# Rework of the start-up phase: value demodulation split from the w/u demodulation, the fold matrix moved ahead of the demodulation rows, and the first-batch work on all engines reordered

A Trainium2 kernel in raw Bass, reviewed for correctness before it was run.

## The reference

~~~python
import numpy as np
import jax
import jax.numpy as jnp
def _softmax(x, axis=-1):
    return jax.nn.softmax(x, axis=axis)
def _gelu(x):
    return jax.nn.gelu(x, approximate=True)
def _silu(x):
    return jax.nn.silu(x)
def _sigmoid(x):
    return jax.nn.sigmoid(x)
def _layernorm(x, axis=-1, eps=1e-05):
    m = jnp.mean(x, axis=axis, keepdims=True)
    v = jnp.var(x, axis=axis, keepdims=True)
    return (x - m) / jnp.sqrt(v + eps)
def _scatter_add(tgt, idx, src, axis=0):
    return tgt.at[idx].add(src)
def _segment_sum(src, seg, n):
    return jax.ops.segment_sum(src, seg, n)
kernel_name = 'mk_adaln_ffn_d1_seqx_r4_5651e8'
def setup_inputs(seed: int=0):
    np.random.seed(seed)
    _w = jnp.asarray
    def _rec_inputs():
        import jax
        import jax.numpy as jnp
        _rk = jax.random.key(seed)
        x = 7.22e-05 + 1 * jax.random.normal(jax.random.fold_in(_rk, 1), (8, 512, 256), jnp.float32)
        _lenS = 512 - jax.random.randint(jax.random.fold_in(_rk, 7), (8,), 0, max(1, 512 // 4) + 1, jnp.int32)
        _lenS2 = 512 - jax.random.randint(jax.random.fold_in(_rk, 8), (8,), 0, max(1, 512 // 4) + 1, jnp.int32)
        cond_2048 = 0.997298 + 0.498944 * jax.random.normal(jax.random.fold_in(_rk, 11), (8, 512), jnp.float32)
        return (x, cond_2048)
    x, cond_2048 = _rec_inputs()
    def _L0_cond_setup():
        import jax, jax.numpy as jnp
        import numpy as np
        EPS_IN = 1e-05
        EPS_DM = 1e-08
        def _dcoef(weight, style):
            return jax.lax.rsqrt(jnp.einsum('oi,bi->bo', jnp.square(weight), jnp.square(style)) + EPS_DM)
        key = jax.random.key(seed)
        ks = jax.random.split(key, 7)
        B, S, H = (8, 256, 256)
        lim = 1.0 / np.sqrt(H)
        u = lambda k, shp: jax.random.uniform(k, shp, jnp.float32, -lim, lim)
        return {'x': jax.random.normal(ks[0], (B, S, H), jnp.float32), 'q_weight': u(ks[1], (H, H)), 'k_weight': u(ks[2], (H, H)), 'v_weight': u(ks[3], (H, H)), 'w_weight': u(ks[4], (H, H)), 'u_weight': u(ks[5], (H, H)), 'styles': jax.random.normal(ks[6], (B, 2 * H), jnp.float32) * 0.5 + 1.0, 'num_heads': 16}
    _L0_cond_all = _L0_cond_setup()
    _L0_cond_in = {k: v for k, v in _L0_cond_all.items() if k in ('q_weight', 'k_weight', 'v_weight', 'w_weight', 'u_weight')}
    del _L0_cond_all
    def _L0_ffn_setup():
        import jax, jax.numpy as jnp
        import numpy as np
        INT8_MAX = 127.0
        def _absmax_scale(x, axes):
            amax = jnp.max(jnp.abs(x), axis=axes, keepdims=True)
            return jnp.maximum(amax, 1e-12) / INT8_MAX
        key = jax.random.key(seed)
        k1, k2 = jax.random.split(key)
        lhs = jax.random.normal(k1, (4, 2048, 256), dtype=jnp.float32)
        rhs = jax.random.normal(k2, (256, 256), dtype=jnp.float32)
        return {'lhs': lhs, 'rhs': rhs}
    _L0_ffn_all = _L0_ffn_setup()
    _L0_ffn_in = {k: v for k, v in _L0_ffn_all.items() if k in ('rhs',)}
    del _L0_ffn_all
    return {'x': x, 'cond_2048': cond_2048, 'L0_cond_q_weight': _L0_cond_in['q_weight'], 'L0_cond_k_weight': _L0_cond_in['k_weight'], 'L0_cond_v_weight': _L0_cond_in['v_weight'], 'L0_cond_w_weight': _L0_cond_in['w_weight'], 'L0_cond_u_weight': _L0_cond_in['u_weight'], 'L0_ffn_rhs': _L0_ffn_in['rhs']}
def reference(x, cond_2048, L0_cond_q_weight, L0_cond_k_weight, L0_cond_v_weight, L0_cond_w_weight, L0_cond_u_weight, L0_ffn_rhs):
    import jax
    import jax.numpy as jnp
    def _L0_cond_ref(x, q_weight, k_weight, v_weight, w_weight, u_weight, styles, num_heads):
        import jax, jax.numpy as jnp
        import numpy as np
        EPS_IN = 1e-05
        EPS_DM = 1e-08
        def _dcoef(weight, style):
            return jax.lax.rsqrt(jnp.einsum('oi,bi->bo', jnp.square(weight), jnp.square(style)) + EPS_DM)
        B, S, H = x.shape
        nh = num_heads
        d = H // nh
        scale = jnp.asarray(d, x.dtype) ** (-0.5)
        s1 = styles[:, :H]
        s2 = styles[:, H:]
        x = x * s1[:, None, :]
        mu = jnp.mean(x, axis=-1, keepdims=True)
        var = jnp.mean(jnp.square(x - mu), axis=-1, keepdims=True)
        x = (x - mu) * jax.lax.rsqrt(var + EPS_IN)
        q_dc = _dcoef(q_weight, s1)
        k_dc = _dcoef(k_weight, s1)
        v_dc = _dcoef(v_weight, s1)
        w_dc = _dcoef(w_weight, s2)
        u_dc = _dcoef(u_weight, s2)
        def heads(t):
            return t.reshape(B, S, nh, d).transpose(0, 2, 1, 3)
        q = heads(jnp.einsum('bsh,oh->bso', x, q_weight) * q_dc[:, None, :])
        k = heads(jnp.einsum('bsh,oh->bso', x, k_weight) * k_dc[:, None, :])
        v_flat = jnp.einsum('bsh,oh->bso', x, v_weight) * v_dc[:, None, :] * s2[:, None, :]
        skip = v_flat
        v = heads(v_flat)
        attn = jnp.einsum('bhqd,bhkd->bhqk', q, k) * scale
        attn = jax.nn.softmax(attn, axis=-1)
        out = jnp.einsum('bhqk,bhkd->bhqd', attn, v).transpose(0, 2, 1, 3).reshape(B, S, H)
        out = jnp.einsum('bsh,oh->bso', out, w_weight) * w_dc[:, None, :]
        skip = jnp.einsum('bsh,oh->bso', skip, u_weight) * u_dc[:, None, :]
        return out + skip
    def _L0_ffn_ref(lhs, rhs):
        import jax, jax.numpy as jnp
        import numpy as np
        INT8_MAX = 127.0
        def _absmax_scale(x, axes):
            amax = jnp.max(jnp.abs(x), axis=axes, keepdims=True)
            return jnp.maximum(amax, 1e-12) / INT8_MAX
        lhs_scale = _absmax_scale(lhs, (2,))
        rhs_scale = _absmax_scale(rhs, (0,))
        q_lhs = jnp.clip(jnp.round(lhs / lhs_scale), -INT8_MAX, INT8_MAX).astype(jnp.int8)
        q_rhs = jnp.clip(jnp.round(rhs / rhs_scale), -INT8_MAX, INT8_MAX).astype(jnp.int8)
        acc = jax.lax.dot_general(q_lhs, q_rhs, (((2,), (0,)), ((), ())), preferred_element_type=jnp.int32)
        return acc.astype(jnp.float32) * lhs_scale * rhs_scale
    x = x + _L0_ffn_ref(_L0_cond_ref(x, L0_cond_q_weight, L0_cond_k_weight, L0_cond_v_weight, L0_cond_w_weight, L0_cond_u_weight, cond_2048, 16), L0_ffn_rhs)
    return x
_drawn_inputs = setup_inputs
def setup_inputs(seed=0):
    import zlib
    import numpy as np
    out = dict(_drawn_inputs(seed))
    spreads = {}
    factors = {}
    for name, (base, spread) in spreads.items():
        noise = np.random.default_rng([zlib.crc32(name.encode()), seed]).standard_normal(out[name].shape)
        drawn = base * np.exp(spread * noise) if base else spread * noise
        out[name] = jnp.asarray(drawn.astype(out[name].dtype))
    for name, factor in factors.items():
        out[name] = (out[name] * factor).astype(out[name].dtype)
    return out
~~~

## The kernel before

This version passed the check below.

Parts that the change does not touch are left out, as marked.

~~~python
from contextlib import ExitStack
import concourse.bass as bass
from concourse import mybir
F32 = mybir.dt.float32
F32R = mybir.dt.float32r
BF16 = mybir.dt.bfloat16
I32 = mybir.dt.int32
ALU = mybir.AluOpType
ACT = mybir.ActivationFunctionType
AX = mybir.AxisListType
P = 128
INT8_MAX = 127.0
MAGIC = 1.5 * 2.0 ** 23
EPS_NORM, EPS_DEMOD, EPS_AMAX = 1e-5, 1e-8, 1e-12
SAFE_SCORE = 60.0
Q_PARTS = (0, 0, 1)
K_PARTS = (0, 1, 0)
PART_PRODUCTS = ((0, 0), (0, 1), (1, 0))
WQ, WK, WV, WW, WU = range(5)
class Tally:
    def __init__(self):
        self.count = 0
# ... lines 23 to 51 left out
def adaln_ffn_kernel(nc, x, cond, wq, wk, wv, ww, wu, rhs, out):
    B, S, H = x.shape
    NH, D = 16, H // 16
    KT = S // P
    HC = H // P
    G = NH // 4
    HG = P // D
    NB = len(Q_PARTS)
    BIAS = NB * D
    ROWS = BIAS + 2
    HALF = P // 2
    NP = NH // 2
    GP = NP // HC
    DV = 32
    ROUNDS = G * KT
    UNITS = 2 * ROUNDS
    SUPER = ROUNDS // 2
    RING = 3
    NW = 3
    M_USES = NH * KT + 1
    STACK = 2 * 2 * NB * 16
    SHIFT = 2 * 2 * 16
    LANES = 4
    LANE_HALF = 2 * 2 * NB // LANES
    ORDER = [("cond", 0, 0), ("sums", 0, 0), ("xt", 0, 0), ("xt", 0, 1), ("sums", 0, 1), ("rows", 0, 0),
             ("rows", 0, 1), ("fold", 0, 0), ("row", 0, 0), ("row", 0, 1)]
    for t in range(B):
        for fill in step_fills(t, B - 1):
            ORDER += fill
    USE = {key: n for n, key in enumerate(ORDER)}
    assert len(USE) == len(ORDER)
    zero_dram = nc.dram_tensor("zero_dram", (2, NP, S), F32).ap()
    rows_dram = nc.dram_tensor("rows_dram", (B, 3, H), F32).ap()
    ctx = ExitStack()
    with ctx:
        def sb(name, shape, dt=F32):
            return ctx.enter_context(nc.sbuf_tensor(name, shape, dt))
        def sem(name):
            return ctx.enter_context(nc.semaphore(name))
# ... lines 91 to 141 left out
        HALF_S = S // 2
# ... lines 143 to 164 left out
        scores = ctx.enter_context(nc.psum_tensor("scores", [P, 4, S], F32))
        o_acc = ctx.enter_context(nc.psum_tensor("o_acc", [P, S], F32))
        work = ctx.enter_context(nc.psum_tensor("work", [P, NW, S], F32))
# ... lines 168 to 215 left out
        def _(sp):
            def load_x(a):
                sp.dma_start(x_sb[:, :, :], x[a].rearrange("(k p) h -> p k h", p=P)).then_inc(x_loaded, 16)
                sp.dma_start(rows[:, 0, :], cond[a, 0:H].partition_broadcast(P)).then_inc(style_loaded, 16)
            def load_rows(a):
                sp.dma_start(rows[:, 1:4, :], rows_dram[a].partition_broadcast(P)).then_inc(rows_loaded, 16)
            def load_residual(z):
                sp.dma_start(x_res[:, :, :], x[z].rearrange("(k p) h -> p k h", p=P)).then_inc(res_loaded, 16)
# ... lines 224 to 231 left out
            def load_stack(a, n, part):
                g, is_k = n // 2, n % 2
                stack, which = (k_stack, K_PARTS) if is_k else (q_stack, Q_PARTS)
                wait((hi_ready, low_ready)[part], a * 4 + (n + 1))
                for j in range(NB):
                    if which[j] == part:
                        for e in range(2):
                            rows_of = slice(e * HALF + j * D, e * HALF + (j + 1) * D)
                            done = stack_loaded[g]
                            if a > 0:
                                done = lane_loaded[issued.count % LANES]
                                if issued.count >= LANES:
                                    wait(done, 16 * (issued.count // LANES))
                                issued.count += 1
                            sp.dma_start(stack[rows_of, a % 2, g * GP:(g + 1) * GP, :].bitcast(F32),
                                         parts[e * HALF:(e + 1) * HALF, n, part, :].bitcast(F32)).then_inc(done, 16)
            def load_shift(a):
                wait(flag_ready, a + 1)
# ... lines 250 to 263 left out
            sp.dma_start(x_sb[:, 0:2, :], first[:, 0:2, :]).then_inc(first_x[0], 16)
            sp.dma_start(rows[:, 0, :], cond[0, 0:H].partition_broadcast(P)).then_inc(style_loaded, 16)
            sp.dma_start(x_sb[:, 2:4, :], first[:, 2:4, :]).then_inc(first_x[1], 16)
            sp.wait_ge(w_loaded[WK], 16)
# ... lines 268 to 288 left out
            for t in range(B):
# ... lines 290 to 296 left out
                if a < B:
# ... lines 298 to 302 left out
                    if a + 1 < B:
                        wait(work_ready, USE[("xt", a, 1)] + 1)
                        load_x(a + 1)
                    for n in range(4):
# ... lines 307 to 322 left out
        def _(pool):
            nc.gpsimd.memset(ident[:, :], 0.0).then_inc(pool_setup, 1)
            pool.wait_ge(pool_setup, 1)
            nc.gpsimd.affine_select(out=ident[:, :], in_=ident[:, :], compare_op=ALU.not_equal, fill=1.0, base=0,
                                    pattern=[[-1, P]], channel_multiplier=1).then_inc(const_ready, 1)
            nc.gpsimd.memset(half[:, :], -0.5).then_inc(pool_setup, 1)
            nc.gpsimd.memset(ones[:, :], 1.0).then_inc(const_ready, 1)
            nc.gpsimd.memset(zero_rows, 0.0).then_inc(pool_setup, 1)
            pool.wait_ge(const_ready, 1)
            nc.gpsimd.tensor_copy(ident_b[:, :], ident[:, :]).then_inc(unit_ready, 1)
            nc.gpsimd.memset(first_batch[:, :], 0.0).then_inc(pool_setup, 1)
            pool.wait_ge(pool_setup, 4)
            nc.gpsimd.memset(first_batch[0:1, :], 1.0).then_inc(pool_setup, 1)
            nc.gpsimd.memset(k_stack[:, 0, :, :].bitcast(F32), 1.0).then_inc(k_cleared, 1)
            pool.wait_ge(pool_setup, 5)
            nc.gpsimd.dma_start(zero_dram.rearrange("j h t -> (j h) t"), zero_rows).then_inc(zero_stored, 16)
            nc.gpsimd.memset(v_aug[:, :, :, :], 1.0).then_inc(pool_setup, 1)
            pool.wait_ge(pool_setup, 6)
            def inverse_root(a):
                pool.wait_ge(var_ready, a + 1)
                nc.gpsimd.tensor_tensor(rstd[:, :], var_eps[:, :], half[:, :].broadcast_to([P, KT]), ALU.pow
                                        ).then_inc(rstd_ready, 1)
            def demodulation():
                some = slice(2 * HC, 5 * HC)
                root, square = demod[:, some, :], demod_t[:, some, :]
                v_demod = demod[:, WV * HC:(WV + 1) * HC, :]
                v_cols = cols[:, :, 2:4].rearrange("p b c -> p c b")
                pool.wait_ge(inverse_ready, 1)
                nc.gpsimd.tensor_tensor(square, root, root, ALU.mult).then_inc(demod_step, 1)
                pool.wait_ge(demod_step, 1)
                nc.gpsimd.tensor_tensor(square, square, demod_sum[:, some, :], ALU.mult).then_inc(demod_step, 1)
                pool.wait_ge(demod_step, 2)
                nc.gpsimd.tensor_scalar(square, square, -0.5, 1.5, ALU.mult, ALU.add).then_inc(demod_step, 1)
                pool.wait_ge(demod_step, 3)
                nc.gpsimd.tensor_tensor(root, root, square, ALU.mult).then_inc(demod_step, 1)
                pool.wait_ge(demod_step, 4)
                nc.gpsimd.tensor_tensor(v_demod, v_demod, cond_t[:, HC:2 * HC, :], ALU.mult).then_inc(demod_ready, 1)
                pool.wait_ge(demod_ready, 1)
                nc.gpsimd.tensor_copy(v_cols, v_demod).then_inc(demod_step, 1)
                pool.wait_ge(demod_step, 5)
            def scale_values(a):
                for c in range(HC):
                    last = nc.gpsimd.tensor_scalar(wv_scaled[:, c, :], wv_nat[:, c, :], cols[:, a, 2 + c:3 + c],
                                                   None, ALU.mult)
                last.then_inc(wvs_ready, 1)
            def demodulate_output(b):
                if b == 0:
                    pool.wait_ge(first_rows, 1)
                else:
                    pool.wait_ge(rows_loaded, b * 16)
                for c in range(HC):
                    last = nc.gpsimd.tensor_tensor(w_demod[:, b % 2, c, :], ww_t[:, c, :], rows[:, 2, :], ALU.mult)
                last.then_inc(wd_ready, 1)
            def square(a, n):
                pool.wait_ge(hi_ready, a * 4 + (n + 1))
                nc.gpsimd.tensor_tensor(squares[:, n, :], parts[:, n, 0, :], parts[:, n, 0, :], ALU.mult
                                        ).then_inc(squares_ready, 1)
            def add_residual(z):
                pool.wait_ge(res_loaded, z * 16 + 16)
                for i in range(1 if z == B - 1 else 2):
                    two = slice(2 * i, 2 * i + 2)
                    pool.wait_ge(res_ready, z * 2 + (i + 1))
                    nc.gpsimd.tensor_tensor(res[:, two, :], res[:, two, :], x_res[:, two, :], ALU.add
                                            ).then_inc(res_added, 1)
            def store(z):
                pool.wait_ge(res_added, z * 2 + 2)
                pool.sem_inc(spare, 1)
                nc.gpsimd.dma_start(out[z].rearrange("(k p) h -> p k h", p=P), res[:, :, :]).then_inc(pool_stored, 16)
            inverse_root(0)
            square(0, 0)
            square(0, 1)
            demodulation()
            pool.wait_ge(w_loaded[WV], 16)
            scale_values(0)
            inverse_root(1)
            nc.gpsimd.memset(k_stack[:, 1, :, :].bitcast(F32), 1.0).then_inc(k_cleared, 1)
            nc.gpsimd.memset(q_stack[:, 1, :, :].bitcast(F32), 0.0).then_inc(q_cleared[1], 1)
            pool.wait_ge(ww_ready, 1)
            for t in range(B):
                a, y = t + 1, t - 2
                if y >= 0:
                    pool.wait_ge(work_ready, USE[("y", y, 1)] + 1)
                demodulate_output(t)
                if a < B:
                    pool.wait_ge(fold_ready, a)
                    pool.sem_inc(spare, 1)
                    scale_values(a)
                    if a + 1 < B:
                        inverse_root(a + 1)
                    for n in range(4):
# ... lines 413 to 420 left out
        def _(act):
            act.dma_start(cond_nat, cond[:, :]).then_inc(cond_loaded, 16)
            for m, w in ((WQ, wq), (WK, wk)):
                act.dma_start(w_nat[m], w.rearrange("(c p) i -> p c i", p=P)).then_inc(w_loaded[m], 16)
            act.wait_ge(const_ready, 2)
            nc.scalar.activation(table[:, :], ones[:, 0:1], ACT.Sqrt)
            def squared(m):
                act.wait_ge(weight_ready, m + 1)
                nc.scalar.activation(w_sq[:, m, :, :], first_bank(m).rearrange("p (c o) -> p c o", c=HC), ACT.Square
                                     ).then_inc(w_sq_ready, 1)
            def rounded(m, dst, done):
                nc.scalar.activation(dst, first_bank(m).rearrange("p (c o) -> p c o", c=HC), ACT.Copy).then_inc(done, 1)
            def roots(chunks, done):
                act.wait_ge(demod_summed, done)
                nc.scalar.activation(demod[:, chunks, :], demod_sum[:, chunks, :], ACT.Sqrt).then_inc(root_ready, 1)
            def first_features(c):
                use = USE[("xt", 0, c)]
                act.wait_ge(work_ready, use + 1)
                nc.scalar.activation(x_t[:, 0, c, :], work[:, use % NW, :], ACT.Copy).then_inc(first_hi, 1)
            squared(WQ)
            squared(WK)
            rounded(WQ, qk_w[:, 0, WQ, :, :], split_hi)
            rounded(WK, qk_w[:, 0, WK, :, :], split_hi)
            roots(slice(0, 2 * HC), 1)
            squared(WV)
            squared(WW)
            squared(WU)
            rounded(WV, vs_w[:, 0, :, 0:H], split_hi)
            first_features(0)
            first_features(1)
            rounded(WU, wu_t[:, :, :], wu_ready)
            rounded(WW, ww_t[:, :, :], ww_ready)
            def high_part(a, n):
                if a == 0:
                    bank = scores[:, n, :]
                    act.wait_ge(first_ready, n + 1)
                    if n == 0:
                        act.wait_ge(cols_ready, 1)
                else:
                    use = USE[("k" if n % 2 else "q", a, n // 2)]
                    bank = work[:, use % NW, :]
                    act.wait_ge(work_ready, use + 1)
                    wait_stack(act, a - 1, n // 2)
                scale = cols[:, a, n // 2:n // 2 + 1] if n % 2 == 0 else 1.0
                nc.scalar.activation(parts[:, n, 0, :], bank, ACT.Copy, scale=scale).then_inc(hi_ready, 1)
            def load_first_keys(n, j):
                for e in range(2):
# ... lines 468 to 470 left out
            def exponentials(r):
                for u in (2 * r, 2 * r + 1):
                    act.wait_ge(st_ready, u + 1)
                    if u % 2 == 0 and r >= RING:
                        act.wait_ge(pv_done, r - RING + 1)
                    pair = 2 * (u % 2)
                    nc.scalar.activation(probs[:, r % RING, pair:pair + 2, :], scores[:, pair:pair + 2, :],
                                         ACT.Exp).then_inc(exp_done, 1)
            def save_first(pair):
                act.wait_ge(pv_done, KT * (2 * pair + 1))
                if pair > 0:
                    act.wait_ge(o_normed, pair)
                nc.scalar.activation(o_raw[:, :], o_acc[:, :], ACT.Copy, scale=in_half[:, 0:1])
                nc.scalar.activation(den[:, :], o_acc[:, :], ACT.Copy, scale=in_half[:, 1:2]).then_inc(o_saved, 1)
            high_part(0, 0)
            high_part(0, 1)
            act.wait_ge(hi_ready, 2)
            act.wait_ge(k_cleared, 1)
            act.sem_inc(spare, 1)
            load_first_keys(1, 0)
            roots(slice(2 * HC, 5 * HC), 2)
            load_first_keys(1, 2)
            high_part(0, 2)
            high_part(0, 3)
            for n in range(2):
                use = USE[("rows", 0, n)]
                act.wait_ge(work_ready, use + 1)
                ms = slice(0, 2) if n == 0 else slice(2, 3)
                nc.scalar.activation(demod_rows[:, ms, :], work[0:B, use % NW, 0:(2 - n) * H].rearrange(
                    "b (m o) -> b m o", m=2 - n), ACT.Copy).then_inc(demod_rows_ready, 1)
                act.wait_ge(demod_rows_ready, n + 1)
                act.sem_inc(work_freed, 1)
            use = USE[("fold", 0, 0)]
            act.wait_ge(work_ready, use + 1)
            nc.scalar.activation(vs_w[:, 0, :, H:2 * H], work[:, use % NW, :].rearrange("p (c o) -> p c o", c=HC), ACT.Copy
                                 ).then_inc(first_hi, 1)
            nc.scalar.activation(table[:, :], ones[:, 0:1], ACT.Exp)
            act.wait_ge(zero_stored, 16)
            act.wait_ge(half_ready, 1)
            act.sem_inc(spare, 1)
            for t in range(B):
                a = t + 1
                for i in range(SUPER):
                    exponentials(t * ROUNDS + 2 * i)
                    if i in (2, 6):
                        save_first(2 * t + i // 4)
                    exponentials(t * ROUNDS + 2 * i + 1)
                    if a < B:
# ... lines 519 to 524 left out
            for i in range(2):
                act.wait_ge(integers_t, i + 1)
                nc.scalar.activation(y_qt[:, :, 2 * i * P:2 * (i + 1) * P],
                                     scores[:, 2 + i, :].rearrange("p (c t) -> p c t", c=HC), ACT.Copy, bias=-MAGIC
                                     ).then_inc(yqt_ready, 1)
        @block.vector
        def _(dve):
            chain, taken = Tally(), Tally()
            def link(instruction):
                instruction.then_inc(dve_step, 1)
                chain.count += 1
                dve.wait_ge(dve_step, chain.count)
            def ready(*key):
                use = USE[key]
                assert use == taken.count, key
                taken.count += 1
                dve.wait_ge(work_ready, use + 1)
                return work[:, use % NW, :]
            def split(hi, lo, value):
                link(nc.vector.tensor_copy(hi, value))
                link(nc.vector.tensor_tensor(lo, value, hi, ALU.subtract))
            def modulate(a):
                dve.wait_ge(x_loaded, a * 16)
                dve.wait_ge(style_loaded, a * 16 + 16)
                link(nc.vector.tensor_tensor(x_sb[:, :, :], x_sb[:, :, :],
                                             rows[:, 0, :].unsqueeze(1).broadcast_to([P, KT, H]), ALU.mult))
            def measure():
                for k in range(KT):
                    last = nc.vector.bn_stats(stats[:, k, :], x_sb[:, k, :])
# ... lines 554 to 557 left out
                link(last)
                nc.vector.tensor_scalar(var_eps[:, :], mv[:, :, 1], EPS_NORM, None, ALU.add).then_inc(var_ready, 1)
            def normalise_x(a):
                dve.wait_ge(rstd_ready, a + 1)
# ... lines 562 to 565 left out
            def features(a, c):
                split(x_t[:, 0, c, :], x_t[:, 1, c, :], ready("xt", a, c))
                dve.sem_inc(work_freed, 1)
                dve.sem_inc(xt_ready, 1)
            def low_part(a, n):
                g = n // 2
                bank = scores[:, n, :] if a == 0 else ready("k" if n % 2 else "q", a, g)
                dve.wait_ge(hi_ready, a * 4 + (n + 1))
                if n % 2:
                    nc.vector.tensor_tensor(parts[:, n, 1, :], bank, parts[:, n, 0, :], ALU.subtract
                                            ).then_inc(low_ready, 1)
                else:
                    nc.vector.scalar_tensor_tensor(parts[:, n, 1, :], bank, cols[:, a, g:g + 1],
                                                   parts[:, n, 0, :], ALU.mult, ALU.subtract
                                                   ).then_inc(low_ready, 1)
                if a > 0:
                    dve.wait_ge(low_ready, a * 4 + (n + 1))
                    dve.sem_inc(work_freed, 1)
            def skip_matrix(a):
                bank = ready("fold", a, 0).rearrange("p (c o) -> p c o", c=HC)
                split(vs_w[:, 0, :, H:2 * H], vs_w[:, 1, :, H:2 * H], bank)
# ... lines 587 to 754 left out
            dve.sem_inc(work_freed, 1)
            nc.vector.tensor_tensor(cond_sq[:, :, :], cond_t[:, :, :], cond_t[:, :, :], ALU.mult).then_inc(cond_ready, 1)
            def rest(m, hi, lo, done):
                dve.wait_ge(split_hi, done)
                nc.vector.tensor_tensor(lo, first_bank(m).rearrange("p (c o) -> p c o", c=HC), hi, ALU.subtract
                                        ).then_inc(split_done, 1)
            def sums(i, chunks):
                n = chunks.stop - chunks.start
                link(nc.vector.tensor_scalar(demod_sum[:, chunks, :],
                                             ready("sums", 0, i)[:, 0:n * B].rearrange("p (c b) -> p c b", b=B),
                                             EPS_DEMOD, None, ALU.add))
                dve.sem_inc(work_freed, 1)
                dve.sem_inc(demod_summed, 1)
            qk_chunks, other_chunks = slice(0, 2 * HC), slice(2 * HC, 5 * HC)
            dve.wait_ge(style_loaded, 16)
            for i in range(2):
                two = slice(2 * i, 2 * i + 2)
                dve.wait_ge(first_x[i], 16)
                link(nc.vector.tensor_tensor(x_sb[:, two, :], x_sb[:, two, :],
                                             rows[:, 0, :].unsqueeze(1).broadcast_to([P, 2, H]), ALU.mult))
                for k in (2 * i, 2 * i + 1):
                    last = nc.vector.bn_stats(stats[:, k, :], x_sb[:, k, :])
            link(last)
            for k in range(KT):
                last = nc.vector.bn_aggr(mv[:, k, :], stats[:, k, :])
            link(last)
            nc.vector.tensor_scalar(var_eps[:, :], mv[:, :, 1], EPS_NORM, None, ALU.add).then_inc(var_ready, 1)
            sums(0, qk_chunks)
            rest(WQ, qk_w[:, 0, WQ, :, :], qk_w[:, 1, WQ, :, :], 1)
            normalise_x(0)
            root, square = demod[:, qk_chunks, :], demod_t[:, qk_chunks, :]
            dve.wait_ge(root_ready, 1)
            link(nc.vector.reciprocal(root, root))
            link(nc.vector.tensor_tensor(square, root, root, ALU.mult))
            link(nc.vector.tensor_tensor(square, square, demod_sum[:, qk_chunks, :], ALU.mult))
            link(nc.vector.tensor_scalar(square, square, -0.5, 1.5, ALU.mult, ALU.add))
            link(nc.vector.tensor_tensor(root, root, square, ALU.mult))
            nc.vector.scalar_tensor_tensor(cols[:, :, 0:2].rearrange("p b c -> p c b"), demod[:, 0:HC, :], float(D) ** -0.5,
                                           demod[:, HC:2 * HC, :], ALU.mult, ALU.mult).then_inc(cols_ready, 1)
            for c in range(HC):
                bank = ready("xt", 0, c)
                dve.wait_ge(first_hi, c + 1)
                link(nc.vector.tensor_tensor(x_t[:, 1, c, :], bank, x_t[:, 0, c, :], ALU.subtract))
                dve.sem_inc(work_freed, 1)
                dve.sem_inc(xt_ready, 1)
            rest(WK, qk_w[:, 0, WK, :, :], qk_w[:, 1, WK, :, :], 2)
            rest(WV, vs_w[:, 0, :, 0:H], vs_w[:, 1, :, 0:H], 3)
            dve.wait_ge(cols_ready, 1)
            low_part(0, 0)
            low_part(0, 1)
            modulate(1)
            sums(1, other_chunks)
            dve.wait_ge(root_ready, 2)
            nc.vector.reciprocal(demod[:, other_chunks, :], demod[:, other_chunks, :]).then_inc(inverse_ready, 1)
            measure()
            with nc.allow_low_precision("only for the bound of the scores"):
                for n in (2, 3):
                    dve.wait_ge(hi_ready, n + 1)
                    nc.vector.tensor_tensor(squares[:, n, :], parts[:, n, 0, :], parts[:, n, 0, :], ALU.mult
                                            ).then_inc(squares_ready, 1)
            low_part(0, 2)
            low_part(0, 3)
            taken.count += 2
            largest_norms(0)
            bank = ready("fold", 0, 0).rearrange("p (c o) -> p c o", c=HC)
            dve.wait_ge(first_hi, HC + 1)
            link(nc.vector.tensor_tensor(vs_w[:, 1, :, H:2 * H], bank, vs_w[:, 0, :, H:2 * H], ALU.subtract))
            dve.sem_inc(work_freed, 1)
            dve.sem_inc(fold_ready, 1)
            bound_flag(0)
            link(nc.vector.tensor_copy(rows[:, 1:3, :], ready("row", 0, 0).rearrange("p (m o) -> p m o", m=2)))
            dve.sem_inc(work_freed, 1)
            link(nc.vector.tensor_copy(rows[:, 3, :], ready("row", 0, 1)[:, 0:H]))
            dve.sem_inc(work_freed, 1)
            dve.sem_inc(first_rows, 1)
            v_and_skip(0, 0)
            row_shift(0)
            for t in range(B):
                a, z, y = t + 1, t - 1, t - 2
                if t == 0:
                    v_and_skip(t, 1)
                    normalise_x(1)
                    v_and_skip(t, 2)
                else:
                    add_second(2 * z + 1)
                    v_and_skip(t, 1)
                    invert(2 * z + 1)
                    v_and_skip(t, 2)
                    normalise(2 * z + 1)
# ... lines 844 to 910 left out
            dve.wait_ge(res_loaded, 16 * B)
            nc.vector.tensor_tensor(res[:, 2:4, :], res[:, 2:4, :], x_res[:, 2:4, :], ALU.add).then_inc(last_added, 1)
        @block.tensor
        def _(pe):
            def transpose(dst, src, rows=P):
                return nc.tensor.transpose(dst, src, ident[0:rows, 0:rows])
            def claim(*key):
                use = USE[key]
                if use >= NW:
                    pe.wait_ge(work_freed, use - NW + 1)
                return work[:, use % NW, :]
            def scores_of(r):
                t, g, kt = r // ROUNDS, r % ROUNDS // KT, r % KT
                if r % ROUNDS == 0 and t >= 2:
                    pe.wait_ge(zero_loaded[t % 2], t // 2 * 32)
                if r % (ROUNDS // HC) == 0:
                    wait_stack(pe, t, r % ROUNDS // (ROUNDS // HC))
                for u in (2 * r, 2 * r + 1):
                    if u >= 2:
                        pe.wait_ge(exp_done, u - 1)
                    head = 4 * (g // 2) + 2 * (u % 2) + g % 2
                    for e in range(2):
                        top = e * HALF
                        last = nc.tensor.matmul(scores[:, 2 * (u % 2) + e, :],
                                                k_stack[top:top + ROWS, t % 2, head, kt * P:(kt + 1) * P],
                                                q_stack[top:top + ROWS, t % 2, head, :], start=True, stop=True)
# ... lines 937 to 948 left out
            def x_transposed(a, c):
# ... lines 950 to 952 left out
                for k in range(KT):
                    last = transpose(bank[:, k * P:(k + 1) * P], x_sb[:, k, c * P:(c + 1) * P])
                last.then_inc(work_ready, 1)
            def projected(kind, a, g):
                if kind == "q" and g == 0:
# ... lines 958 to 969 left out
                for n, (lhs, right) in enumerate(operands):
                    last = nc.tensor.matmul(bank, lhs, right, start=(n == 0), stop=(n == len(operands) - 1))
                last.then_inc(done, 1)
            def skip_matrix(a):
                pe.wait_ge(wvs_ready, a + 1)
                if a == 0:
                    pe.wait_ge(wu_ready, 1)
                bank = claim("fold", a, 0)
                for hc in range(HC):
                    for c in range(HC):
                        last = nc.tensor.matmul(bank[:, hc * H:(hc + 1) * H], wv_scaled[:, c, hc * P:(hc + 1) * P],
                                                wu_t[:, c, :], start=(c == 0), stop=(c == HC - 1))
                last.then_inc(work_ready, 1)
            def values(b, k):
                if k == 0:
# ... lines 985 to 988 left out
                for n, (lhs, right) in enumerate(operands):
                    last = nc.tensor.matmul(bank, lhs, right, start=(n == 0), stop=(n == len(operands) - 1))
                last.then_inc(work_ready, 1)
            def norms(a):
                pe.wait_ge(squares_ready, a * 4 + 4)
                bank = norms_bank(0) if a == 0 else claim("norms", a, 0)
# ... lines 995 to 997 left out
                last.then_inc(norms_summed, 1)
            def norms_transposed(a):
                pe.wait_ge(norms_ready, a + 1)
                transpose(norms_bank(a)[0:1, 0:P], norm_max[:, :]).then_inc(first_norms if a == 0 else work_ready, 1)
            def row_maxima(a, uses_done):
                pe.wait_ge(flag_ready, a + 1)
# ... lines 1004 to 1007 left out
                with pe.Else():
# ... lines 1009 to 1011 left out
                    for k in range(KT):
                        for h in range(NH):
                            n = k * NH + h
                            if n >= NW:
                                pe.wait_ge(m_freed, a * M_USES + (n - NW + 1))
                            rows_of = slice(h // NP * HALF, h // NP * HALF + BIAS)
                            nc.tensor.matmul(work[:, n % NW, :], q_stack[rows_of, a % 2, h % NP, k * P:(k + 1) * P],
# ... lines 1019 to 1026 left out
                pe.nop()
            def transpose_pair(bank, src, i, done):
                for c in range(HC):
                    for k in range(2):
                        last = transpose(bank[:, (2 * c + k) * P:(2 * c + k + 1) * P],
                                         src[:, 2 * i + k, c * P:(c + 1) * P])
                last.then_inc(done, 1)
            def output(z, i):
                pe.wait_ge(o_normed, 2 * z + 2)
# ... lines 1036 to 1038 left out
                for k in range(2):
                    tok = slice((2 * i + k) * P, (2 * i + k + 1) * P)
                    for c in range(HC):
                        last = nc.tensor.matmul(bank[:, k * H:(k + 1) * H], o_n[:, c, tok], w_demod[:, z % 2, c, :],
                                                start=(c == 0), stop=(c == HC - 1))
                last.then_inc(work_ready, 1)
            def last_output(z, i, c):
                if c == 0:
# ... lines 1047 to 1090 left out
            def right_integers():
                pe.wait_ge(rhs_ready, 1)
                bank = claim("rhs", 0, 1)
                for c in range(HC):
                    for kc in range(HC):
                        last = transpose(bank[:, kc * H + c * P:kc * H + (c + 1) * P],
                                         rhs_t[:, c, kc * P:(kc + 1) * P])
                last.then_inc(work_ready, 1)
            def right_scales():
                bank = claim("rhs", 0, 2)
                for c in range(HC):
                    last = nc.tensor.matmul(bank[:, c * P:(c + 1) * P], ones[:, :], rhs_diag[:, c, :],
                                            start=True, stop=True)
                last.then_inc(work_ready, 1)
            def fill(t, i):
                a, z, y = t + 1, t - 1, t - 2
# ... lines 1107 to 1167 left out
            def rows_of_first():
                pe.wait_ge(demod_rows_ready, 2)
                bank = claim("row", 0, 0)
                nc.tensor.matmul(bank[:, :], first_batch[:, :], demod_rows[:, 0:2, :].rearrange("b m o -> b (m o)"),
                                 start=True, stop=True).then_inc(work_ready, 1)
                bank = claim("row", 0, 1)
                nc.tensor.matmul(bank[:, 0:H], first_batch[:, :], demod_rows[:, 2, :],
                                 start=True, stop=True).then_inc(work_ready, 1)
            def keep_clock(bank, n):
                for _ in range(n):
                    nc.tensor.matmul(bank[:, 0:P], ones[:, :], ident[:, :], start=True, stop=True)
# ... lines 1179 to 1182 left out
            for c in range(2 * HC):
                last = transpose(bank[:, c * B:(c + 1) * B], cond_nat[:, c * P:(c + 1) * P], rows=B)
            last.then_inc(work_ready, 1)
            keep_clock(work[:, NW - 1, :], 8)
            def transposed(m):
# ... lines 1188 to 1194 left out
                last.then_inc(weight_ready, 1)
            def summed(bank, m, at):
                pe.wait_ge(w_sq_ready, m + 1)
                style = 0 if m <= WV else HC
# ... lines 1199 to 1204 left out
            transposed(WQ)
            transposed(WK)
            pe.wait_ge(cond_ready, 1)
            bank = claim("sums", 0, 0)
            summed(bank, WQ, 0)
            summed(bank, WK, 1).then_inc(work_ready, 1)
            transposed(WV)
            transposed(WW)
            transposed(WU)
            x_transposed(0, 0)
            x_transposed(0, 1)
            bank = claim("sums", 0, 1)
            keep_clock(bank, 6)
            projected("q", 0, 0)
            projected("k", 0, 0)
            summed(bank, WV, 0)
            summed(bank, WW, 1)
            summed(bank, WU, 2).then_inc(work_ready, 1)
            projected("q", 0, 1)
            projected("k", 0, 1)
            pe.wait_ge(demod_ready, 1)
            for n, ms in enumerate(((WV, WW), (WU,))):
                bank = claim("rows", 0, n)
                for i, m in enumerate(ms):
                    for g in range(HC):
                        last = transpose(bank[0:B, i * H + g * P:i * H + (g + 1) * P], demod[:, m * HC + g, :])
                last.then_inc(work_ready, 1)
            skip_matrix(0)
            norms(0)
            rows_of_first()
            norms_transposed(0)
            values(0, 0)
            row_maxima(0, USE[("v", 0, 0)] + 1)
            for t in range(B):
                for i in range(SUPER):
                    r = t * ROUNDS + 2 * i
                    scores_of(r)
                    if r == 0:
                        values(0, 1)
                    if r > 0:
                        values_of(r - 2)
                        values_of(r - 1)
                    if i == 5 and t < B - 1:
# ... lines 1248 to 1265 left out
_INS = ['x', 'cond_2048', 'L0_cond_q_weight', 'L0_cond_k_weight', 'L0_cond_v_weight', 'L0_cond_w_weight',
        'L0_cond_u_weight', 'L0_ffn_rhs']
def kernel(**inputs):
# ... lines 1269 to 1274 left out
    for name in _INS:
        a = _np.ascontiguousarray(inputs[name])
        arrays[f"in_{name}_dram"] = a
        args.append(nc.dram_tensor(f"in_{name}_dram", a.shape, _mybir.dt.from_np(a.dtype), kind="ExternalInput").ap())
    shape = inputs['x'].shape
    o = nc.dram_tensor("out_0_dram", shape, _mybir.dt.float32, kind="ExternalOutput").ap()
# ... lines 1281 to 1284 left out
~~~

## The change

The change shortens the path to the first attention scores. The value weights get their own sums, square root and Newton step, so `wv_scaled` and the fold matrix no longer wait for the demodulation of `ww` and `wu`. The fold then takes its `work` bank before the two `rows` transposes. `low_part(0, 3)`, `measure()` and `inverse_root(1)` move off the critical path, and a wait on `low_ready` in `scores_of(0)` protects the score banks.

~~~diff
--- before.py
+++ after.py
@@ -72,10 +72,10 @@
     STACK = 2 * 2 * NB * 16
     SHIFT = 2 * 2 * 16
     LANES = 4
     LANE_HALF = 2 * 2 * NB // LANES
-    ORDER = [("cond", 0, 0), ("sums", 0, 0), ("xt", 0, 0), ("xt", 0, 1), ("sums", 0, 1), ("rows", 0, 0),
-             ("rows", 0, 1), ("fold", 0, 0), ("row", 0, 0), ("row", 0, 1)]
+    ORDER = [("cond", 0, 0), ("sums", 0, 0), ("xt", 0, 0), ("xt", 0, 1), ("sums", 0, 1), ("sums", 0, 2),
+             ("fold", 0, 0), ("rows", 0, 0), ("rows", 0, 1), ("row", 0, 0), ("row", 0, 1)]
     for t in range(B):
         for fill in step_fills(t, B - 1):
             ORDER += fill
     USE = {key: n for n, key in enumerate(ORDER)}
@@ -341,26 +341,32 @@
             def inverse_root(a):
                 pool.wait_ge(var_ready, a + 1)
                 nc.gpsimd.tensor_tensor(rstd[:, :], var_eps[:, :], half[:, :].broadcast_to([P, KT]), ALU.pow
                                         ).then_inc(rstd_ready, 1)
-            def demodulation():
-                some = slice(2 * HC, 5 * HC)
-                root, square = demod[:, some, :], demod_t[:, some, :]
+            newton = Tally()
+            def newton_step(chunks, done):
+                root, square = demod[:, chunks, :], demod_t[:, chunks, :]
+                pool.wait_ge(inverse_ready, done)
+                nc.gpsimd.tensor_tensor(square, root, root, ALU.mult).then_inc(demod_step, 1)
+                pool.wait_ge(demod_step, newton.count + 1)
+                nc.gpsimd.tensor_tensor(square, square, demod_sum[:, chunks, :], ALU.mult).then_inc(demod_step, 1)
+                pool.wait_ge(demod_step, newton.count + 2)
+                nc.gpsimd.tensor_scalar(square, square, -0.5, 1.5, ALU.mult, ALU.add).then_inc(demod_step, 1)
+                pool.wait_ge(demod_step, newton.count + 3)
+                nc.gpsimd.tensor_tensor(root, root, square, ALU.mult).then_inc(demod_step, 1)
+                pool.wait_ge(demod_step, newton.count + 4)
+                newton.count += 4
+            def value_demodulation():
                 v_demod = demod[:, WV * HC:(WV + 1) * HC, :]
-                v_cols = cols[:, :, 2:4].rearrange("p b c -> p c b")
-                pool.wait_ge(inverse_ready, 1)
-                nc.gpsimd.tensor_tensor(square, root, root, ALU.mult).then_inc(demod_step, 1)
-                pool.wait_ge(demod_step, 1)
-                nc.gpsimd.tensor_tensor(square, square, demod_sum[:, some, :], ALU.mult).then_inc(demod_step, 1)
-                pool.wait_ge(demod_step, 2)
-                nc.gpsimd.tensor_scalar(square, square, -0.5, 1.5, ALU.mult, ALU.add).then_inc(demod_step, 1)
-                pool.wait_ge(demod_step, 3)
-                nc.gpsimd.tensor_tensor(root, root, square, ALU.mult).then_inc(demod_step, 1)
-                pool.wait_ge(demod_step, 4)
-                nc.gpsimd.tensor_tensor(v_demod, v_demod, cond_t[:, HC:2 * HC, :], ALU.mult).then_inc(demod_ready, 1)
-                pool.wait_ge(demod_ready, 1)
-                nc.gpsimd.tensor_copy(v_cols, v_demod).then_inc(demod_step, 1)
-                pool.wait_ge(demod_step, 5)
+                newton_step(slice(2 * HC, 3 * HC), 1)
+                nc.gpsimd.tensor_tensor(v_demod, v_demod, cond_t[:, HC:2 * HC, :], ALU.mult).then_inc(demod_step, 1)
+                pool.wait_ge(demod_step, newton.count + 1)
+                nc.gpsimd.tensor_copy(cols[:, :, 2:4].rearrange("p b c -> p c b"), v_demod).then_inc(demod_step, 1)
+                pool.wait_ge(demod_step, newton.count + 2)
+                newton.count += 2
+            def other_demodulation():
+                newton_step(slice(3 * HC, 5 * HC), 2)
+                pool.sem_inc(demod_ready, 1)
             def scale_values(a):
                 for c in range(HC):
                     last = nc.gpsimd.tensor_scalar(wv_scaled[:, c, :], wv_nat[:, c, :], cols[:, a, 2 + c:3 + c],
                                                    None, ALU.mult)
@@ -388,16 +394,17 @@
                 pool.wait_ge(res_added, z * 2 + 2)
                 pool.sem_inc(spare, 1)
                 nc.gpsimd.dma_start(out[z].rearrange("(k p) h -> p k h", p=P), res[:, :, :]).then_inc(pool_stored, 16)
             inverse_root(0)
+            value_demodulation()
             square(0, 0)
             square(0, 1)
-            demodulation()
             pool.wait_ge(w_loaded[WV], 16)
             scale_values(0)
-            inverse_root(1)
+            other_demodulation()
             nc.gpsimd.memset(k_stack[:, 1, :, :].bitcast(F32), 1.0).then_inc(k_cleared, 1)
             nc.gpsimd.memset(q_stack[:, 1, :, :].bitcast(F32), 0.0).then_inc(q_cleared[1], 1)
+            inverse_root(1)
             pool.wait_ge(ww_ready, 1)
             for t in range(B):
                 a, y = t + 1, t - 2
                 if y >= 0:
@@ -449,8 +456,9 @@
             first_features(0)
             first_features(1)
             rounded(WU, wu_t[:, :, :], wu_ready)
             rounded(WW, ww_t[:, :, :], ww_ready)
+            roots(slice(2 * HC, 3 * HC), 2)
             def high_part(a, n):
                 if a == 0:
                     bank = scores[:, n, :]
                     act.wait_ge(first_ready, n + 1)
@@ -487,24 +495,24 @@
             act.wait_ge(hi_ready, 2)
             act.wait_ge(k_cleared, 1)
             act.sem_inc(spare, 1)
             load_first_keys(1, 0)
-            roots(slice(2 * HC, 5 * HC), 2)
             load_first_keys(1, 2)
+            roots(slice(3 * HC, 5 * HC), 3)
             high_part(0, 2)
             high_part(0, 3)
+            use = USE[("fold", 0, 0)]
+            act.wait_ge(work_ready, use + 1)
+            nc.scalar.activation(vs_w[:, 0, :, H:2 * H], work[:, use % NW, :].rearrange("p (c o) -> p c o", c=HC), ACT.Copy
+                                 ).then_inc(first_hi, 1)
             for n in range(2):
                 use = USE[("rows", 0, n)]
                 act.wait_ge(work_ready, use + 1)
                 ms = slice(0, 2) if n == 0 else slice(2, 3)
                 nc.scalar.activation(demod_rows[:, ms, :], work[0:B, use % NW, 0:(2 - n) * H].rearrange(
                     "b (m o) -> b m o", m=2 - n), ACT.Copy).then_inc(demod_rows_ready, 1)
                 act.wait_ge(demod_rows_ready, n + 1)
                 act.sem_inc(work_freed, 1)
-            use = USE[("fold", 0, 0)]
-            act.wait_ge(work_ready, use + 1)
-            nc.scalar.activation(vs_w[:, 0, :, H:2 * H], work[:, use % NW, :].rearrange("p (c o) -> p c o", c=HC), ACT.Copy
-                                 ).then_inc(first_hi, 1)
             nc.scalar.activation(table[:, :], ones[:, 0:1], ACT.Exp)
             act.wait_ge(zero_stored, 16)
             act.wait_ge(half_ready, 1)
             act.sem_inc(spare, 1)
@@ -764,9 +772,9 @@
                                              ready("sums", 0, i)[:, 0:n * B].rearrange("p (c b) -> p c b", b=B),
                                              EPS_DEMOD, None, ALU.add))
                 dve.sem_inc(work_freed, 1)
                 dve.sem_inc(demod_summed, 1)
-            qk_chunks, other_chunks = slice(0, 2 * HC), slice(2 * HC, 5 * HC)
+            qk_chunks, v_chunks, other_chunks = slice(0, 2 * HC), slice(2 * HC, 3 * HC), slice(3 * HC, 5 * HC)
             dve.wait_ge(style_loaded, 16)
             for i in range(2):
                 two = slice(2 * i, 2 * i + 2)
                 dve.wait_ge(first_x[i], 16)
@@ -797,38 +805,41 @@
                 link(nc.vector.tensor_tensor(x_t[:, 1, c, :], bank, x_t[:, 0, c, :], ALU.subtract))
                 dve.sem_inc(work_freed, 1)
                 dve.sem_inc(xt_ready, 1)
             rest(WK, qk_w[:, 0, WK, :, :], qk_w[:, 1, WK, :, :], 2)
+            sums(1, v_chunks)
             rest(WV, vs_w[:, 0, :, 0:H], vs_w[:, 1, :, 0:H], 3)
+            dve.wait_ge(root_ready, 2)
+            nc.vector.reciprocal(demod[:, v_chunks, :], demod[:, v_chunks, :]).then_inc(inverse_ready, 1)
             dve.wait_ge(cols_ready, 1)
             low_part(0, 0)
             low_part(0, 1)
             modulate(1)
-            sums(1, other_chunks)
-            dve.wait_ge(root_ready, 2)
+            sums(2, other_chunks)
+            dve.wait_ge(root_ready, 3)
             nc.vector.reciprocal(demod[:, other_chunks, :], demod[:, other_chunks, :]).then_inc(inverse_ready, 1)
-            measure()
             with nc.allow_low_precision("only for the bound of the scores"):
                 for n in (2, 3):
                     dve.wait_ge(hi_ready, n + 1)
                     nc.vector.tensor_tensor(squares[:, n, :], parts[:, n, 0, :], parts[:, n, 0, :], ALU.mult
                                             ).then_inc(squares_ready, 1)
             low_part(0, 2)
-            low_part(0, 3)
-            taken.count += 2
             largest_norms(0)
             bank = ready("fold", 0, 0).rearrange("p (c o) -> p c o", c=HC)
             dve.wait_ge(first_hi, HC + 1)
             link(nc.vector.tensor_tensor(vs_w[:, 1, :, H:2 * H], bank, vs_w[:, 0, :, H:2 * H], ALU.subtract))
             dve.sem_inc(work_freed, 1)
             dve.sem_inc(fold_ready, 1)
             bound_flag(0)
+            low_part(0, 3)
+            taken.count += 2
             link(nc.vector.tensor_copy(rows[:, 1:3, :], ready("row", 0, 0).rearrange("p (m o) -> p m o", m=2)))
             dve.sem_inc(work_freed, 1)
             link(nc.vector.tensor_copy(rows[:, 3, :], ready("row", 0, 1)[:, 0:H]))
             dve.sem_inc(work_freed, 1)
             dve.sem_inc(first_rows, 1)
             v_and_skip(0, 0)
+            measure()
             row_shift(0)
             for t in range(B):
                 a, z, y = t + 1, t - 1, t - 2
                 if t == 0:
@@ -920,8 +931,10 @@
                     pe.wait_ge(work_freed, use - NW + 1)
                 return work[:, use % NW, :]
             def scores_of(r):
                 t, g, kt = r // ROUNDS, r % ROUNDS // KT, r % KT
+                if r == 0:
+                    pe.wait_ge(low_ready, 4)
                 if r % ROUNDS == 0 and t >= 2:
                     pe.wait_ge(zero_loaded[t % 2], t // 2 * 32)
                 if r % (ROUNDS // HC) == 0:
                     wait_stack(pe, t, r % ROUNDS // (ROUNDS // HC))
@@ -1213,27 +1226,28 @@
             transposed(WU)
             x_transposed(0, 0)
             x_transposed(0, 1)
             bank = claim("sums", 0, 1)
-            keep_clock(bank, 6)
+            keep_clock(bank, 2)
+            summed(bank, WV, 0).then_inc(work_ready, 1)
             projected("q", 0, 0)
             projected("k", 0, 0)
-            summed(bank, WV, 0)
-            summed(bank, WW, 1)
-            summed(bank, WU, 2).then_inc(work_ready, 1)
+            bank = claim("sums", 0, 2)
+            summed(bank, WW, 0)
             projected("q", 0, 1)
+            summed(bank, WU, 1).then_inc(work_ready, 1)
             projected("k", 0, 1)
+            skip_matrix(0)
+            norms(0)
             pe.wait_ge(demod_ready, 1)
             for n, ms in enumerate(((WV, WW), (WU,))):
                 bank = claim("rows", 0, n)
                 for i, m in enumerate(ms):
                     for g in range(HC):
                         last = transpose(bank[0:B, i * H + g * P:i * H + (g + 1) * P], demod[:, m * HC + g, :])
                 last.then_inc(work_ready, 1)
-            skip_matrix(0)
-            norms(0)
+            norms_transposed(0)
             rows_of_first()
-            norms_transposed(0)
             values(0, 0)
             row_maxima(0, USE[("v", 0, 0)] + 1)
             for t in range(B):
                 for i in range(SUPER):
~~~

## The check

The check is the build for the chip, then a run in the instruction-level simulator with its race detector on. The run must end, and the outputs must be finite and agree with the reference within bounds. The ways it can end:

A. it passes
B. a data race: two accesses to the same memory (SBUF, PSUM or DRAM) that nothing orders, a PSUM bank conflict among them
C. a semaphore race: a wait that different increments can meet, or an increment or clear that is not ordered with a wait and can change what the wait sees
D. deadlock or hang: instructions wait on each other for ever, whether the build finds the cycle, the simulator stops, or the run times out
E. NaN or inf turns up in an output or on the way
F. wrong values: finite, but they differ from the reference by more than the check allows
G. a read of memory that was never written or still holds another tile's data, or an access out of bounds
H. the build refuses the kernel: no space, an operand or instruction that the hardware rules do not allow, or a check of the builder such as low-precision accumulation
I. the chip stops the program with an error

## The review, before the run

**Bank schedule.** With NW = 3 the new uses are cond 0, sums 1, xt 2 and 3, sums 4 and 5, fold 6, rows 7 and 8, row 9 and 10. DVE's `taken` follows: six `ready` calls, fold at 6, `taken.count += 2`, then row at 9 and 10. The assert in `ready` holds.

**`work_freed` (least trusted).** `claim` waits `pe.wait_ge(work_freed, use - NW + 1)`. This means "the first use-2 uses are free" only if frees arrive in use order. Two engines increment the semaphore: ACT frees `rows`, DVE frees the rest.

- Before the change, ACT freed both rows and only then did the fold copy that increments `first_hi`. DVE waited `dve.wait_ge(first_hi, HC + 1)` before freeing fold, so the frees were chained.
- Now ACT copies fold first, then does rows 0 and 1, each ending in `act.sem_inc(work_freed, 1)`. DVE frees fold after its own subtraction.
- The rows claims need counts 5 and 6, which are the frees of sums 1 and sums 2. Neither needs fold's free. `demod_ready` comes from Pool after `inverse_ready` 2, which DVE raises before it touches fold.
- Six frees are certain by then. The seventh can be fold (DVE) or rows 0 (ACT).
- `claim("row", 0, 0)` is use 9, bank 0, and waits for 7. Fold is use 6, also bank 0. ACT alone can bring the count to 8, which satisfies both row claims.

Other edges into `rows_of_first` do not help.
- `demod_rows_ready` 2 comes from ACT.
- `norms_transposed(0)` waits on `norms_ready`, which belongs to `largest_norms(0)`, and DVE runs that before the fold subtraction.
- `values(0, 0)` comes later in PE order.

So PE's full-bank matmul into bank 0 is not ordered after DVE's `vs_w[:, 1, :, H:2 * H]` read of that bank. Likely: The immediate defect is a wait for 7 that either engine's increment can meet. The data conflict on the PSUM bank follows from it. On likely timing the subtraction may finish first, so values could still come out right.

**Other semaphores, found safe.**
- `demod_step`: 4 + 2 + 4 increments, waits 1 to 6 and 7 to 10, all on Pool. `demod_ready` is raised after the wait for 10, so it covers `v_demod` too.
- `demod_summed` 1, 2, 3 from DVE; `root_ready` 1, 2, 3 from ACT; `inverse_ready` 1, 2 from DVE. All match their waits.
- `squares_ready` has Pool and DVE as unordered sources, but PE waits for the total of 4, so it is unambiguous.
- `first_hi`: three increments, all ACT.

**Deadlock.** Sums 1 needs `work_freed` 2 and `w_sq_ready` 3. ACT's second `roots` needs DVE's sums 1, whose earlier waits are met by earlier ACT work. Sums 2 needs count 3, fold needs 4. Pool's `inverse_root(1)` waits `var_ready` 2 from the moved `measure()`, which precedes `normalise_x(1)` on DVE. No cycle found.

**Score banks.** `low_part(0, 3)` now runs after `bound_flag(0)`, so `flag_ready` no longer protects `scores[:, 3, :]`. The added `pe.wait_ge(low_ready, 4)` does. Stack loads still wait on `low_ready` in the same n order.

**Reuse of `var_eps`, `rstd`, `x_sb`.** The second `measure()` follows `normalise_x(0)`, which waited on `rstd_ready`. `inverse_root(1)` follows `var_ready` 2. Safe.

**Shapes and numerics.** Sums 1 reads 16 columns and sums 2 reads 32, matching the chunks `2*HC:3*HC` and `3*HC:5*HC` and the `at` arguments. Each group is finished with start and stop before another opens in its bank. The arithmetic is unchanged.

**Chances.** A 17%, B 18%, C 56%, D 3%, E 1%, F 2%, G 1%, H 1%, I 1%.

Forecast: C

## The result

The version failed with a data race.

~~~text
PsumBankConflict: PSUM bank conflict (core 0): PE WRITE(work) and the earlier DVE READ(work) both use PSUM bank 5, partitions 0-31, and nothing orders them: the earlier instruction is DVE instruction #46 and engine PE is only synchronized with DVE instructions through #45. Two engines may not access one 2048-byte PSUM bank within the same 32-partition quadrant at the same time, reads included and whether or not their bytes overlap (here partitions 0-127 on DVE and 0-127 on PE): the bank is one single-ported RAM per partition and the hardware does not arbitrate. On trn2 the NEFF runs to completion and NRT reports TRAINIUM_NC_ERROR_TYPE_PSUM_COLLISION (NRT_EXEC_COMPLETED_WITH_ERR, code 1004), a colliding read can return corrupted data and a colliding Activation or DVE write is mostly dropped; measured for every pairing of a PE write, an Activation read or write and a DVE read or write in one block, clean across quadrants and across banks. Order the two with a semaphore wait, or put them on different banks. (neuron-cc's scheduler fences such pairs, in a pass concourse does not run; Tile serializes the accesses to each PSUM bank.)
Prior Instruction I-2297 : DVE TensorTensor wait:S[first_hi]>=3 out=[dt.float32r@vs_w_set+1280:[[2048, 128], [512, 2], [1, 256]]] in=[dt.float32@work_set:[[1536, 128], [1, 512]], dt.float32r@vs_w_set+256:[[2048, 128], [512, 2], [1, 256]]] op=AluOpType.subtract  update:S[dve_step]++1
Current Instruction I-5038 :  PE Matmult wait:S[work_freed]>=7 out=[dt.float32@work_set:[[1536, 128], [1, 512]]] in=[dt.float32@o_n_set:[[1024, 8], [1, 512]], dt.float32@first_batch_set:[[128, 8], [1, 128]]] start_tensor_calc=True stop_tensor_calc=True tile_size=(32, 128) tile_position=(0, 0)  update:S[work_ready]++1
~~~

## The repair

A later version passed the same check. Against the failing version:

~~~diff
--- before.py
+++ after.py
@@ -504,20 +504,18 @@
             act.wait_ge(work_ready, use + 1)
             nc.scalar.activation(vs_w[:, 0, :, H:2 * H], work[:, use % NW, :].rearrange("p (c o) -> p c o", c=HC), ACT.Copy
                                  ).then_inc(first_hi, 1)
             for n in range(2):
                 use = USE[("rows", 0, n)]
                 act.wait_ge(work_ready, use + 1)
                 ms = slice(0, 2) if n == 0 else slice(2, 3)
                 nc.scalar.activation(demod_rows[:, ms, :], work[0:B, use % NW, 0:(2 - n) * H].rearrange(
                     "b (m o) -> b m o", m=2 - n), ACT.Copy).then_inc(demod_rows_ready, 1)
-                act.wait_ge(demod_rows_ready, n + 1)
-                act.sem_inc(work_freed, 1)
             nc.scalar.activation(table[:, :], ones[:, 0:1], ACT.Exp)
             act.wait_ge(zero_stored, 16)
             act.wait_ge(half_ready, 1)
             act.sem_inc(spare, 1)
             for t in range(B):
                 a = t + 1
                 for i in range(SUPER):
                     exponentials(t * ROUNDS + 2 * i)
                     if i in (2, 6):
@@ -824,20 +822,22 @@
                                             ).then_inc(squares_ready, 1)
             low_part(0, 2)
             largest_norms(0)
             bank = ready("fold", 0, 0).rearrange("p (c o) -> p c o", c=HC)
             dve.wait_ge(first_hi, HC + 1)
             link(nc.vector.tensor_tensor(vs_w[:, 1, :, H:2 * H], bank, vs_w[:, 0, :, H:2 * H], ALU.subtract))
             dve.sem_inc(work_freed, 1)
             dve.sem_inc(fold_ready, 1)
             bound_flag(0)
+            taken.count += 2
+            dve.wait_ge(demod_rows_ready, 2)
+            dve.sem_inc(work_freed, 2)
             low_part(0, 3)
-            taken.count += 2
             link(nc.vector.tensor_copy(rows[:, 1:3, :], ready("row", 0, 0).rearrange("p (m o) -> p m o", m=2)))
             dve.sem_inc(work_freed, 1)
             link(nc.vector.tensor_copy(rows[:, 3, :], ready("row", 0, 1)[:, 0:H]))
             dve.sem_inc(work_freed, 1)
             dve.sem_inc(first_rows, 1)
             v_and_skip(0, 0)
             measure()
             row_shift(0)
             for t in range(B):
~~~

## Which parts matter

Each of these was run through the same check:

- only the part of the repair at lines 513 to 514 (from `act.wait_ge(demod_rows_ready, n + 1)`) of the failing version: deadlocked ("DeadlockException: Deadlock detected! / simulate(): machine quiescent with 28 timeline(s) still parked — deadlock: /   core 0 I-1102: parked on SemWait { wait: SyncWait { sync_type: semaphore, id: 161, ant_name: Some("fold_ready"), wait_mode: sem_ge_imm, wait_value: Some(2), wait_reg: None }, receive_overhead_ns: 8 }")
- only the part of the repair at lines 833 to 834 (from `low_part(0, 3)`) of the failing version: failed with a data race, as before

## Why

The fault is in how `work_freed` is counted. `claim` hands out bank `use % NW` after `pe.wait_ge(work_freed, use - NW + 1)`. That wait means "the use three before this one is free" as long as the frees arrive in the order of the uses. Two engines raise the semaphore here. ACT frees the two `rows` uses with `act.sem_inc(work_freed, 1)`, and DVE frees the rest.

In the new `ORDER`, cond is use 0, the sums and xt uses are 1 to 5, fold is 6, the `rows` uses are 7 and 8, and the `row` uses are 9 and 10. Fold and the first `row` use share work bank 0. `scores` takes four banks, `o_acc` one and `work` three, so if they are placed in that order, work bank 0 is PSUM bank 5, as the message says.

`claim("row", 0, 0)` waits for 9 - 3 + 1 = 7. Uses 0 to 5 give six frees. The seventh should be fold's, which DVE raises after its subtraction. But ACT now runs in this order: the fold copy that raises `first_hi`, then the `rows` copies, each followed by a free. None of those steps waits for DVE's subtraction. The `rows` claims themselves need only 5 and 6. So ACT alone can make the count 7, and then 8, while DVE still reads fold.

PE's other waits on this path do not close the gap. `demod_rows_ready` comes from ACT. `norms_transposed(0)` waits on `norms_ready`, and the subtraction comes after `largest_norms(0)` in DVE order. The message agrees: PE is synchronized with DVE through #45, and the subtraction is #46. The pair it names is DVE's TensorTensor with `S[first_hi]>=3` and PE's Matmult with `S[work_freed]>=7`.

Before the change, ACT freed both `rows` uses and only then made the fold copy. DVE waited for that copy at `dve.wait_ge(first_hi, HC + 1)` before it freed fold. The two engines' frees were therefore chained in use order. Moving fold ahead of `rows`, in `ORDER` and in ACT's copies, broke that chain: nothing now makes ACT's frees wait for DVE's fold free.

The repair has two halves.
- It removes ACT's `act.wait_ge(demod_rows_ready, n + 1)` and `act.sem_inc(work_freed, 1)`.
- It has DVE, after its own fold free, execute `dve.wait_ge(demod_rows_ready, 2)` and `dve.sem_inc(work_freed, 2)`.

All start-up frees in the lines shown now come from DVE, in use order. The seventh cannot precede the subtraction, because `link` waits for it before the free. ACT's reads of the `rows` banks stay covered, since `demod_rows_ready` is raised by those copies. This restores a real order and is a cure.

The runs of parts show that both halves are needed. With only the DVE half, ACT's early frees remain and the run fails with a data race as before. With only the ACT half, two increments are missing and the run deadlocks. By the count, every claim after `rows` then waits for all earlier frees, so no two such claims can be in flight. The timeline shown is parked on `fold_ready` at 2, so start-up had been passed. The full cycle runs through lines left out and is not settled.

Moving `taken.count += 2` ahead of `low_part(0, 3)` has no effect on the race. That call takes no work bank for batch 0, and the counter exists only while the kernel is built.

The evidence does not settle whether the two accesses overlapped in simulated time.

## On a chip

Yes, if the two accesses meet in time: the PSUM page of the Trainium skill states that a TensorE write and a VectorE read on one bank and quadrant raise `PSUM_COLLISION`, end with status 1004 and can return wrong data to the reader, here the low part of the fold matrix in `vs_w`. If the matmul finished first, the subtraction would read the `row` values instead of fold, which follows from the code. How often the timing would allow either is not shown.

## The review in hindsight

The review named the cause and chose another letter. It numbered the uses, saw that "ACT alone can bring the count to 8, which satisfies both row claims", and named the pair of accesses and work bank 0 that the tool reported. The deciding step was asking which engine raises the seventh free, and comparing ACT's old and new order.

The step that went wrong is the letter drawn from "The immediate defect is a wait for 7 that either engine's increment can meet. The data conflict on the PSUM bank follows from it." The first of these sentences does not hold of the code: before the wait for 7, PE has waited for `demod_rows_ready` 2, which ACT raises only after its free of `rows` 0, and the six earlier frees are certain too, so the wait is already met without fold's free and is not ambiguous; what is left at this claim, `claim("row", 0, 0)`, is the bank conflict.

The code before the change does not decide between B and C: it also raised `work_freed` from ACT and DVE and passed, but there the frees were chained through `first_hi`, so the increments as well as the accesses were ordered. The change took away both orders, among them the one between DVE's read and PE's write on one bank, which the review had itself found missing.

## What to carry to other kernels

When one counting semaphore guards a ring of buffers and several engines raise it, a wait for n by itself proves that n frees happened, not which ones. After any reordering of the users, list the uses by number and ask whether the frees of later uses can reach the count before the earlier one. Whether several engines raise the frees or one does, check that they are chained in use order and that each is raised by the access it stands for or comes after a wait on the completion of that access or an explicit drain, and move the increments as a whole: in the runs above, removing ACT's increments alone deadlocked, and adding DVE's alone left the race.
